# Gated cross-attention followed by a shared and routed expert feed-forward

A Trainium2 kernel in raw Bass, and a series of changes to it. Each change is traced through the code, then its result is given.

The kernel pipelines 32 tiles of 128 tokens through normalisation, cross-attention, a shared feed-forward and top-4 routing over 32 experts. `token_steps` unrolls the first and last groups of four steps and runs the rest in a `Fori`, and `tile_at` gives each stage its tile by lag. Routed rows are then worked off as `MT` = 160 blocks of 128 rows: Pool gathers them, PE, ACT and DVE compute the expert, and Pool adds the result into `out`. SP keeps two experts' weights in the two slots of `ew13` and `ew2`, refilled when `ed_made` shows that the old expert's blocks are done. All ordering between engines is by explicit semaphores such as `base1_ready`, `ew_loaded` and `ed_made`.

## The inputs

The reference program's inputs, by name, type and shape:

~~~text
x: float32 [8, 512, 512]
ctx_1024: float32 [8, 64, 256]
mask_BxS2_bf1: bool [8, 64]
g_xattn: float32 [1]
g_ffn: float32 [1]
L0_xattn_Wq: float32 [512, 2048]
L0_xattn_Wk: float32 [256, 1024]
L0_xattn_Wv: float32 [256, 1024]
L0_xattn_Wo: float32 [2048, 512]
L0_ffn_norm_w: float32 [512]
L0_ffn_gate_w: float32 [32, 512]
L0_ffn_w13: float32 [32, 512, 512]
L0_ffn_w2: float32 [32, 256, 512]
L0_ffn_shared_gate_w: float32 [512, 256]
L0_ffn_shared_up_w: float32 [512, 256]
L0_ffn_shared_down_w: float32 [256, 512]
~~~

## The kernel

This version passes the check below. Parts that the changes do not touch are left out, as marked.

~~~python
import concourse.bass as bass
from concourse import mybir
from contextlib import ExitStack
F32 = mybir.dt.float32
F32R = mybir.dt.float32r
BF16 = mybir.dt.bfloat16
I32 = mybir.dt.int32
U32 = mybir.dt.uint32
U8 = mybir.dt.uint8
ALU = mybir.AluOpType
ACT = mybir.ActivationFunctionType
AX_X = mybir.AxisListType.X
P = 128
B, T, D = 8, 512, 512
S, DV = 64, 256
H, G, DH = 16, 8, 128
E, K, I = 32, 4, 256
N = B * T
TILES = N // P
TPB = T // P
DC = D // P
IC = I // P
HS = H * S
HC = HS // P
CAP = 2 * N * K // E
BLK = N // P
PADBLK = E * BLK
MT = N * K // P + E
MTP = 2 * P
SCALE = float(DH) ** -0.5
LN_EPS, RMS_EPS = 1e-5, 1e-6
SQUASH = 1e30
ARENA = 128 * 1024
def ap(t, offset, dims):
    return bass.AP(tensor=t[:].tensor, offset=offset, ap=dims)
class Count:
    def __init__(self, eng, sem):
        self.eng, self.sem, self.n = eng, sem, 0
    def done(self, ins):
        self.n += 1
        ins.then_inc(self.sem, 1)
        self.eng.wait_ge(self.sem, self.n)
    def restart(self):
        if self.n:
            self.eng.wait_ge(self.sem, self.n)
            self.eng.sem_inc(self.sem, -self.n)
            self.n = 0
def wait(eng, sem, value):
    if not isinstance(value, int) or value > 0:
        eng.wait_ge(sem, value)
def token_steps(eng, body, counts=()):
    for j in range(TPB):
        body(0, j)
    for c in counts:
        c.restart()
    with eng.Fori(1, B) as beta:
        for j in range(TPB):
            body(beta, j)
        for c in counts:
            c.restart()
    for j in range(TPB):
        body(B, j)
def tile_at(beta, j, lag):
    t = TPB * beta + (j - lag)
    if isinstance(t, int) and not 0 <= t < TILES:
        return None
    return t
def batch_of(beta, j, lag):
    return beta + (j - lag) // TPB
def flamingo(nc, x, ctx, mask, g_xattn, g_ffn, wq, wk, wv, wo, norm_w, gate_w, w13, w2, sg, su, sdn, out):
    es = ExitStack()
    nc.disable_value_cache = True
    with es:
        base = (nc.sbuf_base + 31) // 32 * 32
        es.enter_context(nc.sbuf_tensor("arena", [P, ARENA // 4], F32))
        KB = 1024
        def at(name, shape, dt, kb):
            return nc.alloc_sbuf_tensor_at(name, shape, dt, offset=base + int(kb * KB))
        def sb(name, shape, dt=F32):
            return es.enter_context(nc.sbuf_tensor(name, shape, dt))
        def dram(name, shape, dt=F32):
            return nc.dram_tensor(name, shape, dt, kind="Internal").ap()
        def sem(name):
            return es.enter_context(nc.semaphore(name))
# ... lines 85 to 171 left out
        bank = [es.enter_context(nc.psum_tensor(f"bank{i}", [P, 512], F32)) for i in range(8)]
# ... lines 173 to 196 left out
        attn_made, x2_ready, ln2_ready, hs_ready, hn_ready, h_ready = (
            sem("attn_made"), sem("x2_ready"), sem("ln2_ready"), sem("hs_ready"), sem("hn_ready"), sem("h_ready"))
        base1_ready, h_stored = sem("base1_ready"), sem("h_stored")
        ht_made, ht_hi, ht_split = sem("ht_made"), sem("ht_hi"), sem("ht_split")
        logits_made, logits_kept, gu_made, tanh_ready, act_ready = (
            sem("logits_made"), sem("logits_kept"), sem("gu_made"), sem("tanh_ready"), sem("act_ready"))
        at_made, at_hi, at_split = sem("at_made"), sem("at_hi"), sem("at_split")
        down_made, base_ready = sem("down_made"), sem("base_ready")
        base_stored = [sem("base_stored0"), sem("base_stored1")]
        pads_stored = sem("pads_stored")
        ranks_kept = sem("ranks_kept")
        chosen_ready, ranks_made, rw_shifted, rw_exp, rows_ready, slots_written = (
            sem("chosen_ready"), sem("ranks_made"), sem("rw_shifted"), sem("rw_exp"), sem("rows_ready"),
            sem("slots_written"))
        tix_ready, blocks_loaded, rec4_ready, rec4_turned, tables_ready = (
            sem("tix_ready"), sem("blocks_loaded"), sem("rec4_ready"), sem("rec4_turned"), sem("tables_ready"))
        ew_loaded = sem("ew_loaded")
        eg_made = sem("eg_made")
        hg_loaded = [sem(f"hg_loaded{i}") for i in range(4)]
        et_made, et_copied, egu_made, eth_made, eact_made = (
            sem("et_made"), sem("et_copied"), sem("egu_made"), sem("eth_made"), sem("eact_made"))
        eat_made, eat_copied, ed_made, ey_ready, y_added = (
            sem("eat_made"), sem("eat_copied"), sem("ed_made"), sem("ey_ready"), sem("y_added"))
        def plain_wait(eng, sem, value):
            value = value if isinstance(value, int) else eng.snap(value)
            eng.wait_ge(consts_made, 2)
            eng.wait_ge(sem, value)
        x_rows = x.rearrange("b t d -> (b t) d")
        wq_rows = wq.rearrange("(c p) n -> c p n", p=P)
        def m_place(hl, h):
            e = h % 2
            return ap(m_st, hl * B * HS + (h // 2) * 2 * S + e * S,
                      [[2 * B * HS, P], [2 * HS, B // 2], [HS + (S if e == 0 else -S), 2], [1, S]])
        def valid(n):
            return not isinstance(n, int) or 0 <= n < MT
        def expert_steps(eng, body):
            for v in range(8):
                body(v, v % 4)
            with eng.Fori(2, MT // 4) as i:
                for j in range(4):
                    body(4 * i + j, j)
            for j in range(2):
                body(MT + j, j)
        block = es.enter_context(nc.Block())
        @block.sync
        def _(sp):
# ... lines 243 to 254 left out
            def load_group(g, q):
                for dst, src in ((wkg, wk), (wvg, wv)):
                    sp.dma_start(dst[:, q], src.rearrange("(c p) (g n) -> g p c n", p=P, n=DH)[bass.ds(g, 1)].rearrange(
                        "o p c n -> p (o c) n")).then_inc(gw_loaded[q], 16)
                sp.dma_start(wog[:, q], wo.rearrange("(g e p) n -> g p e n", e=2, p=P)[bass.ds(g, 1)].rearrange(
                    "o p e n -> p (o e) n")).then_inc(gw_loaded[q], 16)
            def store_group(g, q):
                sp.wait_ge(vw_split, (B) * g + B)
                for hl in range(2):
                    for odd in range(2):
                        for half in range(2):
                            row = vw_dram[:, :, hl].rearrange("(p q) r g n -> q r p g n", q=2)[
                                half ^ odd, half * S:half * S + S]
                            sp.dma_start(row[:, :, bass.ds(g, 1), :].rearrange("r p o n -> r (p o) n"),
                                         vw_st[half * S:half * S + S, q, hl, odd].bitcast(F32)).then_inc(vw_stored[q], 16)
# ... lines 270 to 302 left out
            def load_mw(b):
                q = b % 2
                sp.dma_start(m_sb[:, bass.ds(q, 1)].bitcast(F32).rearrange("p o h c n -> p (o h) c n"),
                             m_dram[bass.ds(b, 1)].rearrange("o p h c n -> p (o h) c n")).then_inc(mw_loaded, 16)
                sp.dma_start(vw_sb[:, bass.ds(q, 1)].bitcast(F32).rearrange("p o h g n -> p (o h) g n"),
                             vw_dram[bass.ds(b, 1)].rearrange("o p h g n -> p (o h) g n")).then_inc(mw_loaded, 16)
            sp.wait_ge(shared_split, 2)
            sp.wait_ge(gate_turned, 1)
# ... lines 311 to 314 left out
            def step(beta, j):
                t = tile_at(beta, j, -1)
                if t is not None:
                    wait(sp, x2_ready, t - 3)
                    sp.dma_start(x_sb[:, (j + 1) % 4], x_rows[bass.ds(t * P, P)]).then_inc(x_loaded[(j + 1) % 4], 16)
                t = tile_at(beta, j, 3)
                if t is not None:
                    sp.wait_ge(h_ready, t + 1)
                    sp.dma_start(h_dram[bass.ds(t * P, P)], h_sb[:]).then_inc(h_stored, 16)
                t = tile_at(beta, j, 4)
                if t is not None:
                    sp.wait_ge(base_ready, t + 1)
                    sp.dma_start(out[bass.ds(t * P, P)], base_sb[:, j % 2]).then_inc(base_stored[j % 2], 16)
            for j in range(TPB):
                step(0, j)
# ... lines 330 to 332 left out
                    if j == 1:
                        sp.wait_ge(attn_made, beta * TPB)
                        sp.wait_ge(mw_loaded, beta * 32 + 32)
                        load_mw(beta + 1)
            for beta in (B - 1, B):
                for j in range(TPB):
                    step(beta, j)
            sp.wait_ge(attn_made, TILES)
            def load_expert(e, q):
                sp.dma_start(ew13[:, q], w13[bass.ds(e, 1)].rearrange("o (c p) n -> p (o c) n", p=P)).then_inc(ew_loaded, 16)
                sp.dma_start(ew2[:, q], w2[bass.ds(e, 1)].rearrange("o (c p) n -> p (o c) n", p=P)).then_inc(ew_loaded, 16)
            for e in range(2):
                if e:
                    sp.wait_ge(ew_loaded, 32 * e)
                load_expert(e, e)
            sp.wait_ge(tables_ready, 2)
            with sp.Fori(1, E // 2) as i:
                for q in range(2):
                    last = sp.value_load(end_i[0:1, bass.ds(2 * i + (q - 2), 1)], min_val=1, max_val=MT + 1)
                    sp.wait_ge(ew_loaded, 64 * i + 32 * q)
                    sp.wait_ge(ed_made, last)
                    load_expert(2 * i + q, q)
        @block.gpsimd
        def _(pool):
            own = Count(pool, pool_step)
            own.done(pool.memset(ident[:], 0.0))
            own.done(pool.affine_select(out=ident[:], in_=ident[:], compare_op=ALU.not_equal, fill=1.0, base=0,
                                        pattern=[[-1, P]], channel_multiplier=1))
            pool.iota(iota_e[:], pattern=[[1, E]], base=0, channel_multiplier=0,
                      allow_small_or_imprecise_dtypes=True).then_inc(ident_made, 1)
            own.done(pool.memset(prob[:], 0.0))
            pool.iota(ap(prob, 0, [[HS, P], [2, P]]), pattern=[[1, P]], base=N, channel_multiplier=0,
                      allow_small_or_imprecise_dtypes=True).then_inc(consts_made, 1)
            own.done(pool.memset(ones[:], 1.0))
            own.done(pool.affine_select(out=row0[:], in_=ones[:], compare_op=ALU.is_equal, fill=0.0, base=0,
                                        pattern=[[0, P]], channel_multiplier=1))
            own.done(pool.affine_select(out=tri[:], in_=ones[:], compare_op=ALU.is_gt, fill=0.0, base=0,
                                        pattern=[[1, P]], channel_multiplier=-1))
            own.done(pool.iota(iota_p[:], pattern=[[0, 1]], base=0, channel_multiplier=1,
                               allow_small_or_imprecise_dtypes=True))
            own.done(pool.iota(tokid[:], pattern=[[P, TPB]], base=0, channel_multiplier=1,
                               allow_small_or_imprecise_dtypes=True))
            pool.iota(carry[:, TPB, :], pattern=[[N, E]], base=0, channel_multiplier=0,
                      allow_small_or_imprecise_dtypes=True).then_inc(consts_made, 1)
            pool.wait_ge(slots_cleared, 32)
            def scatter(tiles, b):
                plain_wait(pool, rows_ready, b + 1)
                for jt in tiles:
                    for k in range(K):
                        pool.indirect_dma_start(
                            out=slot_dram, out_offset=bass.IndirectOffsetOnAxis(ap=row_i[:, jt, k:k + 1], axis=0),
                            in_=rec[:, jt, k, :], in_offset=None).then_inc(slots_written, 16)
            own.done(pool.memset(half_power[:], -0.5))
            own.done(pool.memset(gx[:, 4:5], 1.0))
            pool.wait_ge(tanh_made, 1)
            def step(beta, j):
                t = tile_at(beta, j, 3)
                if t is not None:
                    pool.wait_ge(var2_ready, t + 1)
# ... lines 392 to 402 left out
                if t is not None:
                    pool.wait_ge(hs_ready, t + 1)
                    wait(pool, base_stored[(j - 3) % 2], beta * 32 + 16 * ((j - 3) // 2))
                    pool.tensor_tensor(base_sb[:, (j - 3) % 2], x2[:], hs[:], ALU.add).then_inc(base1_ready, 1)
                t = tile_at(beta, j, 0)
                if t is not None:
                    pool.wait_ge(var1_ready, t + 1)
                    own.done(pool.tensor_tensor(st1[:, 12:13], st1[:, 8:9], half_power[:, 0:1], ALU.pow))
                    pool.tensor_scalar(st1[:, 13:14], st1[:, 12:13], st1[:, 6:7], -1.0, ALU.mult, ALU.mult).then_inc(
                        ln1_ready, 1)
                if j == 3 and not (isinstance(beta, int) and beta == 0):
                    scatter(range(TPB), beta - 1)
            token_steps(pool, step, [own])
            pool.wait_ge(tix_ready, 1)
            pool.wait_ge(slots_written, 16 * K * TILES)
            slot_blocks = slot_dram.rearrange("(n s) w -> n (s w)", s=P)
            for hf in range(2):
                pool.indirect_dma_start(out=blocks[:, hf], out_offset=None, in_=slot_blocks,
                                        in_offset=bass.IndirectOffsetOnAxis(ap=tix[:, hf, 0:1], axis=0)).then_inc(
                    blocks_loaded, 16)
                pool.indirect_dma_start(out=id1023[:, hf], out_offset=None, in_=slot_dram,
                                        in_offset=bass.IndirectOffsetOnAxis(ap=tix[:, hf, 1:2], axis=0)).then_inc(
                    blocks_loaded, 16)
            pool.wait_ge(tables_ready, 2)
            pool.wait_ge(h_stored, 16 * TILES)
            for q in range(2):
                pool.wait_ge(base_stored[q], 16 * TILES // 2)
            pool.wait_ge(pads_stored, 16)
            def gather(n, q):
                wait(pool, et_made, n - 3)
                own.done(pool.tensor_copy(src4[:, q:q + 1], src_i[:, bass.ds(n, 1)]))
                pool.indirect_dma_start(out=hg[:, q], out_offset=None, in_=h_dram,
                                        in_offset=bass.IndirectOffsetOnAxis(ap=src4[:, q:q + 1], axis=0)).then_inc(
                    hg_loaded[q], 16)
            def add_out(n, q):
                wait(pool, y_added, 16 * n)
                pool.wait_ge(ey_ready, n + 1)
                own.done(pool.tensor_copy(dst1[:], dst_i[:, bass.ds(n, 1)]))
                pool.indirect_dma_start(out=out, out_offset=bass.IndirectOffsetOnAxis(ap=dst1[:], axis=0),
                                        in_=ey[:, q], in_offset=None, compute_op=ALU.add).then_inc(y_added, 16)
            for n in range(4):
                gather(n, n)
            own.restart()
            with pool.Fori(0, MT // 4 - 1) as i:
                for q in range(4):
                    add_out(4 * i + q, q)
                    gather(4 * i + (q + 4), q)
                own.restart()
            for n in range(MT - 4, MT):
                add_out(n, n % 4)
            pool.wait_ge(y_added, 16 * MT)
        @block.scalar
        def _(act):
            copy = ACT.Copy
            act.wait_ge(small_loaded, 16 * 9)
            act.activation(gx[:, 2:4], gx[:, 0:2], ACT.Tanh).then_inc(tanh_made, 1)
            for c in range(2):
                act.wait_ge(ctx_turned, c + 1)
                act.activation(ctxt[:, c], bank[c][:], copy).then_inc(ctx_copied, 1)
            def group(g, q):
                act.wait_ge(kv_made, 2 * g + 1)
                act.activation(kt[:, bass.ds(g, 1)].rearrange("p o n -> p (o n)"), bank[0][:], copy, scale=SCALE).then_inc(kv_copied, 1)
                act.wait_ge(kv_made, 2 * g + 2)
                wait(act, vw_made, B * g)
                act.activation(vt[:, 0], bank[1][:], copy).then_inc(kv_copied, 1)
                act.activation(vt[:, 1].rearrange("k (p q s) -> k p q s", q=2, s=S),
                               ap(bank[1], S, [[512, P], [2 * S, B // 2], [-S, 2], [1, S]]), copy).then_inc(kv_copied, 1)
                if not (isinstance(g, int) and g < 2):
                    act.wait_ge(vw_stored[q], 64 * (g - q))
                for n in range(B):
# ... lines 473 to 484 left out
            def m_block(c):
                for h4 in range(H // 4):
                    act.wait_ge(wq_turned, (H // 4) * c + (h4 + 1))
                    wait(act, m_made, H * (c - 1) + 4 * h4 + 4)
                    act.activation(wqt[:, h4 * 512:(h4 + 1) * 512], bank[h4 % 2][:], copy).then_inc(wq_copied, 1)
                    for h in range(4 * h4, 4 * h4 + 4):
                        if h == 0:
                            wait(act, m_stored, 32 * c)
                        act.wait_ge(m_made, H * c + (h + 1))
                        act.activation(m_place(0, h), bank[2 + h % 4][:].rearrange("p (a q s) -> p a q s", q=2, s=S),
                                       copy).then_inc(m_hi, 1)
            for c in range(DC):
                m_block(c)
            def step(beta, j):
                t = tile_at(beta, j, 4)
                if t is not None:
                    act.wait_ge(at_made, t + 1)
                    act.activation(sactt[:, 0], ps_t[0][:, 0:I], copy).then_inc(at_hi, 1)
                t = tile_at(beta, j, 3)
                if t is not None:
                    act.wait_ge(ln2_ready, t + 1)
                    wait(act, base1_ready, t)
                    act.activation(hs[:], x2[:], ACT.Identity, bias=st2[:, 18:19], scale=st2[:, 16:17]).then_inc(hs_ready, 1)
                    wait(act, h_stored, 16 * t)
                    wait(act, ht_made, t)
                    act.activation(h_sb[:], x2[:], ACT.Identity, bias=st2[:, 19:20], scale=st2[:, 17:18]).then_inc(
                        hn_ready, 1)
                if j == 3 and not (isinstance(beta, int) and beta == 0):
                    act.wait_ge(rw_shifted, beta)
                    act.activation(posn[:], posn[:], ACT.Exp)
                    act.activation(rw[:, 0], rw[:, 0], ACT.Exp).then_inc(rw_exp, 1)
                t = tile_at(beta, j, 0)
                if t is not None:
                    act.wait_ge(ln1_ready, t + 1)
                    wait(act, xt_made, t)
                    act.activation(xn[:], x_sb[:, j], ACT.Identity, bias=st1[:, 13:14], scale=st1[:, 12:13]).then_inc(
                        xn_ready, 1)
                t = tile_at(beta, j, 3)
                if t is not None:
                    act.wait_ge(ht_made, t + 1)
                    act.activation(ht[:, 0], ps_t[2][:], copy).then_inc(ht_hi, 1)
                t = tile_at(beta, j, 2)
                if t is not None:
# ... lines 528 to 540 left out
                if t is not None:
                    act.wait_ge(shifted, t + 1)
                    act.activation(prob[:], prob[:], ACT.Exp).then_inc(exp_made, 1)
            token_steps(act, step)
            def expert_step(v, j):
                if valid(v - 2):
                    act.wait_ge(eat_made, v - 2 + 1)
                    act.activation(eactt[:, j % 2], bank[3][:, 0:I], copy).then_inc(eat_copied, 1)
                if valid(v):
                    act.wait_ge(et_made, v + 1)
                    act.activation(hgt[:, j % 2], bank[2][:], copy).then_inc(et_copied, 1)
                if valid(v - 1):
                    act.wait_ge(egu_made, v - 1 + 1)
                    wait(act, eact_made, v - 2)
                    act.activation(eth[:, (j - 1) % 2], bank[6 + (j - 1) % 2][:, 0:I], ACT.Tanh, scale=0.5).then_inc(
                        eth_made, 1)
            expert_steps(act, expert_step)
        @block.tensor
        def _(pe):
            SPLIT = ((0, 0), (1, 0), (0, 1))
# ... lines 561 to 585 left out
            def turn(c, h4):
                pe.wait_ge(wq_loaded[c % 2], 16 * (c // 2 + 1))
                for h in range(4 * h4, 4 * h4 + 4):
                    mm = pe.transpose(bank[h4 % 2][:, (h % 4) * P:(h % 4) * P + P], wqc[:, c % 2, h * P:h * P + P], ident[:])
                mm.then_inc(wq_turned, 1)
# ... lines 591 to 611 left out
            def scores(t, half, q):
                first = True
                for c in range(DC):
                    for a, m in SPLIT:
                        pe.matmul(ps_s[half][:], xnt[:, a, c * P:c * P + P],
                                  m_sb[:, bass.ds(q, 1), m, c, half * 512:half * 512 + 512].rearrange("p o n -> p (o n)"),
                                  start=first, stop=False)
                        first = False
            def step(beta, j):
# ... lines 621 to 631 left out
                if td is not None:
                    pe.wait_ge(at_split, td + 1)
                    pe.wait_ge(x2_ready, min(td + 2, TILES) if isinstance(td, int) else td + 2)
                    first = True
                    for c in range(IC):
# ... lines 637 to 690 left out
                if tp is not None:
# ... lines 692 to 694 left out
                    for half in range(2):
                        pe.wait_ge(pt_split, 2 * tp + (half + 1))
                        for c in range(4 * half, 4 * half + 4):
                            for a, m in SPLIT:
                                mm = pe.matmul(ps_od[:], pt[:, a, c * P:c * P + P],
                                               vw_sb[:, bass.ds(bp % 2, 1), m, c].rearrange("p o n -> p (o n)"),
                                               start=first, stop=(c == HC - 1 and (a, m) == SPLIT[-1]))
                                first = False
                    mm.then_inc(attn_made, 1)
                if th is not None:
                    pe.wait_ge(act_ready, th + 1)
                    for c in range(IC):
                        mm = pe.transpose(ps_t[0][:, c * P:c * P + P], sact[:, c * P:c * P + P], ident[:])
                    mm.then_inc(at_made, 1)
            token_steps(pe, step)
            for hf in range(2):
                pe.wait_ge(rec4_ready, hf + 1)
                for r in range(4):
                    mm = pe.transpose(bank[2 + hf][:, r * P:r * P + P], rec4[:, hf, r], ident[:])
                mm.then_inc(rec4_turned, 1)
            pe.wait_ge(tables_ready, 2)
            pe.sem_inc(ed_made, 1)
            def expert_step(v, j):
                if valid(v - 1):
                    n = v - 1
                    e = pe.value_load(exp_i[0:1, bass.ds(n, 1)], min_val=0, max_val=E - 1)
                    pe.wait_ge(ew_loaded, e * 32 + 32)
                    pe.wait_ge(et_copied, n + 1)
                    wait(pe, eact_made, n - 1)
                    q = e % 2
                    for c in range(DC):
                        mm = pe.matmul(bank[6 + (j - 1) % 2][:], hgt[:, (j - 1) % 2, c * P:c * P + P],
                                       ew13[:, bass.ds(q, 1), c].rearrange("p o n -> p (o n)"),
                                       start=c == 0, stop=c == DC - 1)
                    mm.then_inc(egu_made, 1)
                if valid(v - 2):
                    pe.wait_ge(eact_made, v - 2 + 1)
                    for c in range(IC):
                        mm = pe.transpose(bank[3][:, c * P:c * P + P], eact[:, j % 2, c * P:c * P + P], ident[:])
                    mm.then_inc(eat_made, 1)
                if valid(v):
                    pe.wait_ge(hg_loaded[j], 4 * v + (16 - 4 * j))
                    for c in range(DC):
                        mm = pe.transpose(bank[2][:, c * P:c * P + P], hg[:, j, c * P:c * P + P], ident[:])
                    mm.then_inc(et_made, 1)
                if valid(v - 2):
                    n = v - 2
                    pe.wait_ge(eat_copied, n + 1)
                    wait(pe, ey_ready, n - 1)
                    e = pe.value_load(exp_i[0:1, bass.ds(n, 1)], min_val=0, max_val=E - 1)
                    q = e % 2
                    for c in range(IC):
                        mm = pe.matmul(bank[j % 2][:], eactt[:, j % 2, c * P:c * P + P],
                                       ew2[:, bass.ds(q, 1), c].rearrange("p o n -> p (o n)"),
                                       start=c == 0, stop=c == IC - 1)
                    mm.then_inc(ed_made, 1)
            expert_steps(pe, expert_step)
        @block.vector
        def _(dve):
# ... lines 754 to 757 left out
            dve.tensor_copy(mask_ft[:], mask8c[:]).then_inc(masks_made, 1)
            ts(bias[:].rearrange("p b s -> p (b s)"), mask8[:], -1.0, SQUASH, ALU.add, ALU.mult).then_inc(masks_made, 1)
            dve.wait_ge(shared_loaded, 64)
            own.done(dve.tensor_copy(swg[:, 0], wst[:]))
# ... lines 762 to 765 left out
            def group(g, q):
                if not (isinstance(g, int) and g < 2):
                    dve.wait_ge(vw_stored[q], 64 * (g - q))
                for n in range(B):
                    dve.wait_ge(vw_hi, B * g + (n + 1))
                    stt(out=vw_st[:, q, 1, n % 2, n // 2], in0=bank[2 + n % 4][:],
                        scalar=mask_ft[:, n % 2, n // 2:n // 2 + 1],
                        in1=f(vw_st[:, q, 0, n % 2, n // 2]), op0=ALU.mult, op1=ALU.subtract).then_inc(vw_split, 1)
# ... lines 774 to 791 left out
            def step(beta, j):
# ... lines 793 to 798 left out
                if t is not None:
                    dve.wait_ge(attn_made, t + 1)
                    wait(dve, base1_ready, t)
                    wait(dve, hn_ready, t)
                    stt(out=x2[:], in0=ps_od[:], scalar=gx[:, 2:3], in1=x_sb[:, (j - 3) % 4], op0=ALU.mult,
                        op1=ALU.add).then_inc(x2_ready, 1)
                    dve.wait_ge(x2_ready, t + 1)
                    own.done(dve.bn_stats(st2[:, 0:6], x2[:]))
                    own.done(dve.bn_aggr(st2[:, 6:8], st2[:, 0:6]))
                    ts(st2[:, 8:9], st2[:, 7:8], LN_EPS, None, ALU.add)
                    ts(st2[:, 9:10], st2[:, 7:8], 1.0 + RMS_EPS, LN_EPS * RMS_EPS, ALU.mult, ALU.add).then_inc(var2_ready, 1)
                t = tile_at(beta, j, 2)
                if t is not None:
                    dve.wait_ge(exp_made, t + 1)
                    own.done(dve.tensor_reduce(mx[:, 1, :], prob[:].rearrange("p (h s) -> p h s", s=S), AX_X, ALU.add))
                    wait(dve, probs_ready, t)
                    dve.reciprocal(mx[:, 2, :], mx[:, 1, :]).then_inc(rinv_made, 1)
                t = tile_at(beta, j, 3)
                if t is not None:
                    dve.wait_ge(hn_ready, t + 1)
                    tt(h_sb[:], h_sb[:], normw[:], ALU.mult).then_inc(h_ready, 1)
                t = tile_at(beta, j, 4)
                if t is not None:
                    dve.wait_ge(down_made, t + 1)
                    if isinstance(t, int) and t == TILES - 1:
                        dve.wait_ge(base1_ready, TILES)
                    stt(out=base_sb[:, j % 2], in0=ps_od[:], scalar=gx[:, 3:4], in1=base_sb[:, j % 2], op0=ALU.mult,
                        op1=ALU.add).then_inc(base_ready, 1)
                t = tile_at(beta, j, 0)
                if t is not None:
                    dve.wait_ge(x_loaded[j], 16 * beta + 16)
                    wait(dve, xn_ready, t)
                    own.done(dve.bn_stats(st1[:, 0:6], x_sb[:, j]))
                    own.done(dve.bn_aggr(st1[:, 6:8], st1[:, 0:6]))
                    ts(st1[:, 8:9], st1[:, 7:8], LN_EPS, None, ALU.add).then_inc(var1_ready, 1)
                t = tile_at(beta, j, 3)
                if t is not None:
                    dve.wait_ge(ht_hi, t + 1)
                    tt(ht[:, 1], ps_t[2][:], f(ht[:, 0]), ALU.subtract).then_inc(ht_split, 1)
                if j == 3 and not prologue:
                    dve.wait_ge(ranks_made, beta)
                    dve.tensor_copy(ranks[:], ps_l[:, P:3 * P]).then_inc(ranks_kept, 1)
                t = tile_at(beta, j, 2)
                if t is not None:
                    for half in range(2):
                        dve.wait_ge(pt_hi, 2 * t + (half + 1))
                        tt(pt[:, 1, half * 512:half * 512 + 512], ps_t[half][:], f(pt[:, 0, half * 512:half * 512 + 512]),
                           ALU.subtract).then_inc(pt_split, 1)
                if j == 3 and not prologue:
                    routing_rows(beta)
                t = tile_at(beta, j, 3)
# ... lines 850 to 880 left out
            def routing_choices(beta):
                wait(dve, logits_kept, TPB * beta)
                dve.tensor_copy(idxf[:], idx8[:, :, 0:K])
                tt(posn[:], logit[:, 0], top8[:, :, 0:1].to_broadcast([P, TPB, E]), ALU.subtract)
                tt(rw[:, 0], top8[:, :, 0:K], top8[:, :, 0:1].to_broadcast([P, TPB, K]), ALU.subtract).then_inc(
                    rw_shifted, 1)
                dve.wait_ge(rw_shifted, beta)
                own.done(tt(onehot[:], iota_e[:].unsqueeze(1).unsqueeze(1).to_broadcast([P, TPB, K, E]),
                            idxf[:].unsqueeze(3).to_broadcast([P, TPB, K, E]), ALU.is_equal))
                with nc.allow_low_precision(reason="sums of at most one 1"):
                    dve.tensor_reduce(chosen[:], onehot[:].rearrange("p t k e -> p t e k"), AX_X, ALU.add).then_inc(
                        chosen_ready, 1)
            def routing_rows(beta):
                dve.wait_ge(rw_exp, beta)
                own.done(dve.tensor_reduce(rws[:, 0], posn[:], AX_X, ALU.add))
                own.done(dve.reciprocal(rws[:, 1], rws[:, 0]))
                own.done(tt(rw[:, 1], rw[:, 0], rws[:, 1].unsqueeze(2).to_broadcast([P, TPB, K]), ALU.mult))
                own.done(dve.tensor_reduce(rws[:, 2], rw[:, 1], AX_X, ALU.add))
                own.done(dve.reciprocal(rws[:, 3], rws[:, 2]))
                wait(dve, slots_written, (beta - 1) * (16 * K * TPB))
                tt(rec[:, :, :, 1], rw[:, 1], rws[:, 3].unsqueeze(2).to_broadcast([P, TPB, K]), ALU.mult)
                dve.tensor_copy(rec[:, :, :, 0], tokid[:].unsqueeze(2).to_broadcast([P, TPB, K]))
                dve.wait_ge(ranks_kept, beta)
                own.done(dve.tensor_copy(carry[:, 0], carry[:, TPB]))
                ts(tokid[:], tokid[:], float(T), None, ALU.add)
                for i in range(TPB):
                    own.done(tt(carry[:, i + 1], carry[:, i], ranks[:, P + i * E:P + i * E + E], ALU.add))
                own.done(tt(posn[:], ranks[:, 0:P].rearrange("p (t e) -> p t e", e=E), carry[:, 0:TPB], ALU.add))
                ranked = logit[:, 1]
                for k in range(K):
                    own.done(tt(ranked, onehot[:, :, k], posn[:], ALU.mult))
                    own.done(dve.tensor_reduce(rw[:, 2, :, k], ranked, AX_X, ALU.add))
                dve.tensor_copy(row_i[:], rw[:, 2]).then_inc(rows_ready, 1)
            token_steps(dve, step, [own])
            dve.wait_ge(attn_made, TILES)
            own.done(stt(out=cnt[:, 0], in0=iota_e[:], scalar=-float(N), in1=carry[:, TPB], op0=ALU.mult, op1=ALU.add))
            own.done(ts(cnt_i[:, 0], cnt[:, 0], float(P - 1), None, ALU.add))
            own.done(dve.tensor_single_scalar(cnt_i[:, 1], cnt_i[:, 0], 7, ALU.arith_shift_right))
            own.done(dve.tensor_copy(cnt[:, 1], cnt_i[:, 1]))
            own.done(dve.memset(cnt[:, 2], 1.0))
            own.done(dve.tensor_tensor_scan(cnt[:, 3], cnt[:, 2], cnt[:, 1], 0.0, ALU.mult, ALU.add))
            own.done(ts(end_i[:], cnt[:, 3], 1.0, None, ALU.add))
            for hf in range(2):
                me = tsm[:, hf]
                own.done(ts(me[:, 0:1], iota_p[:], float(P * hf), None, ALU.add))
                own.done(ts(tcmp[:, hf, 0], cnt[:, 3], me[:, 0:1], None, ALU.is_le))
                own.done(dve.tensor_reduce(me[:, 1:2], tcmp[:, hf, 0], AX_X, ALU.add))
                own.done(tt(tcmp[:, hf, 1], tcmp[:, hf, 0], cnt[:, 3], ALU.mult))
                own.done(dve.tensor_reduce(me[:, 2:3], tcmp[:, hf, 1], AX_X, ALU.max))
                own.done(tt(me[:, 3:4], me[:, 0:1], me[:, 2:3], ALU.subtract))
                own.done(ts(me[:, 4:5], me[:, 1:2], float(BLK), me[:, 3:4], ALU.mult, ALU.add))
                own.done(ts(me[:, 5:6], me[:, 4:5], float(PADBLK), None, ALU.min))
                own.done(ts(me[:, 6:7], me[:, 1:2], float(N), float(CAP - 1), ALU.mult, ALU.add))
                own.done(ts(me[:, 7:8], me[:, 6:7], float(PADBLK * P + P - 1), None, ALU.min))
                own.done(ts(me[:, 8:9], me[:, 3:4], float(CAP // P), None, ALU.is_ge))
                own.done(ts(me[:, 9:10], me[:, 1:2], float(E - 1), None, ALU.min))
                own.done(dve.tensor_copy(tix[:, hf, 0:1], me[:, 5:6]))
                ins = dve.tensor_copy(tix[:, hf, 1:2], me[:, 7:8])
# ... lines 939 to 942 left out
            for hf in range(2):
# ... lines 944 to 948 left out
                own.done(tt(rec4[:, hf, 1], ids, rec4[:, hf, 1], ALU.subtract))
                own.done(ts(rec4[:, hf, 1], rec4[:, hf, 1], float(N - 1), None, ALU.min))
                own.done(ts(rec4[:, hf, 2], ws, gx[:, 3:4], 0.5, ALU.mult, ALU.mult))
                dve.tensor_copy(rec4[:, hf, 3], me[:, 9:10].to_broadcast([P, P])).then_inc(rec4_ready, 1)
            for hf in range(2):
                dve.wait_ge(rec4_turned, hf + 1)
                cut = slice(hf * P, hf * P + P)
                dve.tensor_copy(dst_i[:, cut], bank[2 + hf][:, 0:P])
                dve.tensor_copy(src_i[:, cut], bank[2 + hf][:, P:2 * P])
                dve.tensor_copy(wcol[:, cut], bank[2 + hf][:, 2 * P:3 * P])
                dve.tensor_copy(exp_i[:, cut], bank[2 + hf][:, 3 * P:4 * P]).then_inc(tables_ready, 1)
            def expert_step(v, j):
                if valid(v - 1):
                    n = v - 1
                    q = (j - 1) % 2
                    dve.wait_ge(eth_made, n + 1)
                    wait(dve, eat_made, n - 1)
                    stt(out=eact[:, q], in0=eth[:, q], scalar=1.0, in1=bank[6 + q][:, 0:I], op0=ALU.add,
                        op1=ALU.mult).then_inc(eg_made, 1)
                    dve.wait_ge(eg_made, n + 1)
                    stt(out=eact[:, q], in0=eact[:, q], scalar=wcol[:, bass.ds(n, 1)], in1=bank[6 + q][:, I:2 * I],
                        op0=ALU.mult, op1=ALU.mult).then_inc(eact_made, 1)
                if valid(v - 2):
                    n = v - 2
                    dve.wait_ge(ed_made, n + 2)
                    wait(dve, y_added, 16 * (n - 3))
                    dve.tensor_copy(ey[:, (j - 2) % 4], bank[j % 2][:]).then_inc(ey_ready, 1)
            expert_steps(dve, expert_step)
_INS = ["x", "ctx_1024", "mask_BxS2_bf1", "g_xattn", "g_ffn", "L0_xattn_Wq", "L0_xattn_Wk", "L0_xattn_Wv",
        "L0_xattn_Wo", "L0_ffn_norm_w", "L0_ffn_gate_w", "L0_ffn_w13", "L0_ffn_w2", "L0_ffn_shared_gate_w",
        "L0_ffn_shared_up_w", "L0_ffn_shared_down_w"]
def kernel(**inputs):
    import numpy as _np
    import concourse.bacc as _bacc
    from concourse import mybir as _mybir
    from concourse.bass_utils import run_bass_kernel_spmd as _run
    nc = _bacc.Bacc("TRN2", target_bir_lowering=False, num_devices=1)
    arrays, args = {}, []
    for name in _INS:
# ... lines 988 to 991 left out
        args.append(nc.dram_tensor(f"in_{name}_dram", a.shape, _mybir.dt.from_np(a.dtype), kind="ExternalInput").ap())
    args.append(nc.dram_tensor("out_0_dram", (N + P, D), _mybir.dt.float32, kind="ExternalOutput").ap())
# ... lines 994 to 997 left out
~~~

## The check

Each version is built for the chip and then run in the instruction-level simulator with its race detector on. The run must end, and the outputs must be finite and agree with the reference within bounds. A version can fail by a data race (a PSUM bank conflict among them), a semaphore race, a deadlock, NaN or inf, wrong values, a read of memory that it has not written, or a refusal by the build. The simulator fills memory that was never written with NaN and refuses most reads of bytes that still belong to an earlier tile.

## Change 1, to the kernel above

~~~diff
--- before.py
+++ after.py
@@ -211,7 +211,7 @@
         tix_ready, blocks_loaded, rec4_ready, rec4_turned, tables_ready = (
             sem("tix_ready"), sem("blocks_loaded"), sem("rec4_ready"), sem("rec4_turned"), sem("tables_ready"))
         ew_loaded = sem("ew_loaded")
-        eg_made = sem("eg_made")
+        src_copied, dst_copied, eg_made = sem("src_copied"), sem("dst_copied"), sem("eg_made")
         hg_loaded = [sem(f"hg_loaded{i}") for i in range(4)]
         et_made, et_copied, egu_made, eth_made, eact_made = (
             sem("et_made"), sem("et_copied"), sem("egu_made"), sem("eth_made"), sem("eact_made"))
@@ -348,9 +348,9 @@
             sp.wait_ge(tables_ready, 2)
             with sp.Fori(1, E // 2) as i:
                 for q in range(2):
-                    last = sp.value_load(end_i[0:1, bass.ds(2 * i + (q - 2), 1)], min_val=1, max_val=MT + 1)
+                    last = sp.value_load(end_i[0:1, bass.ds(2 * i + (q - 2), 1)], min_val=0, max_val=MT)
+                    sp.wait_ge(ed_made, last)
                     sp.wait_ge(ew_loaded, 64 * i + 32 * q)
-                    sp.wait_ge(ed_made, last)
                     load_expert(2 * i + q, q)
         @block.gpsimd
         def _(pool):
@@ -430,24 +430,24 @@
             pool.wait_ge(pads_stored, 16)
             def gather(n, q):
                 wait(pool, et_made, n - 3)
-                own.done(pool.tensor_copy(src4[:, q:q + 1], src_i[:, bass.ds(n, 1)]))
+                pool.tensor_copy(src4[:, q:q + 1], src_i[:, bass.ds(n, 1)]).then_inc(src_copied, 1)
+                plain_wait(pool, src_copied, n + 1)
                 pool.indirect_dma_start(out=hg[:, q], out_offset=None, in_=h_dram,
                                         in_offset=bass.IndirectOffsetOnAxis(ap=src4[:, q:q + 1], axis=0)).then_inc(
                     hg_loaded[q], 16)
             def add_out(n, q):
                 wait(pool, y_added, 16 * n)
+                pool.tensor_copy(dst1[:], dst_i[:, bass.ds(n, 1)]).then_inc(dst_copied, 1)
                 pool.wait_ge(ey_ready, n + 1)
-                own.done(pool.tensor_copy(dst1[:], dst_i[:, bass.ds(n, 1)]))
+                plain_wait(pool, dst_copied, n + 1)
                 pool.indirect_dma_start(out=out, out_offset=bass.IndirectOffsetOnAxis(ap=dst1[:], axis=0),
                                         in_=ey[:, q], in_offset=None, compute_op=ALU.add).then_inc(y_added, 16)
             for n in range(4):
                 gather(n, n)
-            own.restart()
             with pool.Fori(0, MT // 4 - 1) as i:
                 for q in range(4):
                     add_out(4 * i + q, q)
                     gather(4 * i + (q + 4), q)
-                own.restart()
             for n in range(MT - 4, MT):
                 add_out(n, n % 4)
             pool.wait_ge(y_added, 16 * MT)
@@ -509,10 +509,10 @@
                     wait(act, ht_made, t)
                     act.activation(h_sb[:], x2[:], ACT.Identity, bias=st2[:, 19:20], scale=st2[:, 17:18]).then_inc(
                         hn_ready, 1)
-                if j == 3 and not (isinstance(beta, int) and beta == 0):
-                    act.wait_ge(rw_shifted, beta)
-                    act.activation(posn[:], posn[:], ACT.Exp)
-                    act.activation(rw[:, 0], rw[:, 0], ACT.Exp).then_inc(rw_exp, 1)
+                    if j == 3:
+                        act.wait_ge(rw_shifted, beta)
+                        act.activation(posn[:], posn[:], ACT.Exp)
+                        act.activation(rw[:, 0], rw[:, 0], ACT.Exp).then_inc(rw_exp, 1)
                 t = tile_at(beta, j, 0)
                 if t is not None:
                     act.wait_ge(ln1_ready, t + 1)
@@ -713,7 +713,6 @@
                     mm = pe.transpose(bank[2 + hf][:, r * P:r * P + P], rec4[:, hf, r], ident[:])
                 mm.then_inc(rec4_turned, 1)
             pe.wait_ge(tables_ready, 2)
-            pe.sem_inc(ed_made, 1)
             def expert_step(v, j):
                 if valid(v - 1):
                     n = v - 1
@@ -820,8 +819,6 @@
                 t = tile_at(beta, j, 4)
                 if t is not None:
                     dve.wait_ge(down_made, t + 1)
-                    if isinstance(t, int) and t == TILES - 1:
-                        dve.wait_ge(base1_ready, TILES)
                     stt(out=base_sb[:, j % 2], in0=ps_od[:], scalar=gx[:, 3:4], in1=base_sb[:, j % 2], op0=ALU.mult,
                         op1=ALU.add).then_inc(base_ready, 1)
                 t = tile_at(beta, j, 0)
@@ -919,7 +916,7 @@
             own.done(dve.tensor_copy(cnt[:, 1], cnt_i[:, 1]))
             own.done(dve.memset(cnt[:, 2], 1.0))
             own.done(dve.tensor_tensor_scan(cnt[:, 3], cnt[:, 2], cnt[:, 1], 0.0, ALU.mult, ALU.add))
-            own.done(ts(end_i[:], cnt[:, 3], 1.0, None, ALU.add))
+            own.done(dve.tensor_copy(end_i[:], cnt[:, 3]))
             for hf in range(2):
                 me = tsm[:, hf]
                 own.done(ts(me[:, 0:1], iota_p[:], float(P * hf), None, ALU.add))
@@ -970,7 +967,7 @@
                         op0=ALU.mult, op1=ALU.mult).then_inc(eact_made, 1)
                 if valid(v - 2):
                     n = v - 2
-                    dve.wait_ge(ed_made, n + 2)
+                    dve.wait_ge(ed_made, n + 1)
                     wait(dve, y_added, 16 * (n - 3))
                     dve.tensor_copy(ey[:, (j - 2) % 4], bank[j % 2][:]).then_inc(ey_ready, 1)
             expert_steps(dve, expert_step)
~~~

The change gives the `src4` and `dst1` copies their own semaphores, removes the head start of `ed_made`, swaps two SP waits, drops a `base1_ready` wait and moves the routing Exp pair under the tile guard. Two things are to be checked: whether the Exp pair runs once per batch on `posn` and `rw` already shifted, and whether the last `base_sb` update still follows Pool's write.

The Exp pair now stands under `t = tile_at(beta, j, 3)`, where its old guard excluded `beta == 0`. `token_steps` calls `body(0, 3)`; there t = 4 * 0 + (3 - 3) = 0, so the pair runs. `act.wait_ge(rw_shifted, beta)` asks for 0 and holds nothing back. DVE's shift in `routing_choices` writes `posn` from the logits of four tiles, behind `wait(dve, logits_kept, TPB * beta)`. ACT makes `h_sb` for tile 1 only in `body(1, 0)`, behind this pair in its own program, so the first batch's shift cannot have run and `posn` is read unwritten. At `beta` = 8 the tile is 32 and `tile_at` returns None, so the last batch gets no Exp.

The last `base_sb` update is a second fault. It belongs to tile 31 in step (8, 3), where the lag-3 tile is None, so DVE's latest `wait(dve, base1_ready, t)` asked for 31 and Pool's write is the 32nd. That step ends the token loop; the `posn` read comes in its fourth step and is met first.

Verdict: it reads memory that it has not written, or goes out of bounds.

Result: the version read memory that it had not written, or went out of bounds.

~~~text
RuntimeError: Attempt to read data for sbuf tensor posn (id: 82) accessed memory that's uninitialized
~~~

## Change 2, to the kernel above

~~~diff
--- before.py
+++ after.py
@@ -919,7 +919,7 @@
             own.done(dve.tensor_copy(cnt[:, 1], cnt_i[:, 1]))
             own.done(dve.memset(cnt[:, 2], 1.0))
             own.done(dve.tensor_tensor_scan(cnt[:, 3], cnt[:, 2], cnt[:, 1], 0.0, ALU.mult, ALU.add))
-            own.done(ts(end_i[:], cnt[:, 3], 1.0, None, ALU.add))
+            own.done(dve.tensor_copy(end_i[:], cnt[:, 3]))
             for hf in range(2):
                 me = tsm[:, hf]
                 own.done(ts(me[:, 0:1], iota_p[:], float(P * hf), None, ALU.add))
~~~

The change fills `end_i` with a plain copy of the running block count in `cnt[:, 3]` instead of that count plus one. Two things are to be checked: whether SP's wait on `ed_made` for `last` still covers every matmul that reads the weight slot `load_expert` refills, and whether every value loaded from `end_i` lies within `min_val=1` and `max_val=MT + 1`.

PE runs `pe.sem_inc(ed_made, 1)` before the expert steps and then adds 1 with the last down matmul of each block, so `ed_made` reads n + 2 once block n is done. For expert e, SP loads `end_i` at e - 2. That entry is now C, the running block count, so the blocks of experts up to e - 2 are 0 to C - 1. A count of C arrives after block C - 2.

In `expert_step`, block C - 1 has its down matmul in step v = C + 1, one step after block C - 2's. `load_expert(2 * i + q, q)` can therefore write `ew2[:, q]` while PE has yet to read expert e - 2 from that slot. The `ew_loaded` waits PE passes by then are for experts up to e - 1, so they do not order that read against expert e's write.

For the bounds, index 29 is the last loaded; (16384 + 30 * 127) / 128 gives at most 157, below `MT + 1`. The lower bound of 1 now needs expert 0 to own a block. The `ew2` slot is read and rewritten unordered.

Verdict: it fails with a data race.

Result: the version failed with a data race.

~~~text
RaceCondition: Single-core race (core 0)
READ(ew2_63) without proper synchronization with prior op WRITE(ew2_63) that updates ew_loaded to 96, but this READ only waited on ew_loaded >= 64. The prior op is SDMA packets on HWDGE queue of SP (qSPDynamicHW) engines 0,1,2,3,4,5,6,7,8,9,10,11,12,13,14,15 (#233 on engine 0).
Prior Instruction I-726 :  SP DMACopy out=[dt.float32@ew2_63_set:[[2048, 128], [512, 2], [1, 512]], R64[SP_bcreg0_lo:SP_bcreg0_hi]] in=[dt.float32@in_L0_ffn_w2_dram_set:R[SP_tmp_724][[512, 128], [65536, 2], [1, 512]], R64[SP_bcreg0_lo:SP_bcreg0_hi]] queue=qSPDynamicHW mode=Copy oob_is_err=True cce_op=AluOpType.bypass single_packet=False ant_dge_precooked=True  update:S[ew_loaded]+=16
[cut]
~~~

## Change 3, to the kernel above

This one passes the check and is taken as given; some later changes start from it.

~~~diff
--- before.py
+++ after.py
@@ -348,7 +348,7 @@
             sp.wait_ge(tables_ready, 2)
             with sp.Fori(1, E // 2) as i:
                 for q in range(2):
-                    last = sp.value_load(end_i[0:1, bass.ds(2 * i + (q - 2), 1)], min_val=1, max_val=MT + 1)
+                    last = sp.value_load(end_i[0:1, bass.ds(2 * i + (q - 2), 1)], min_val=0, max_val=MT)
                     sp.wait_ge(ew_loaded, 64 * i + 32 * q)
                     sp.wait_ge(ed_made, last)
                     load_expert(2 * i + q, q)
@@ -713,7 +713,6 @@
                     mm = pe.transpose(bank[2 + hf][:, r * P:r * P + P], rec4[:, hf, r], ident[:])
                 mm.then_inc(rec4_turned, 1)
             pe.wait_ge(tables_ready, 2)
-            pe.sem_inc(ed_made, 1)
             def expert_step(v, j):
                 if valid(v - 1):
                     n = v - 1
@@ -970,7 +969,7 @@
                         op0=ALU.mult, op1=ALU.mult).then_inc(eact_made, 1)
                 if valid(v - 2):
                     n = v - 2
-                    dve.wait_ge(ed_made, n + 2)
+                    dve.wait_ge(ed_made, n + 1)
                     wait(dve, y_added, 16 * (n - 3))
                     dve.tensor_copy(ey[:, (j - 2) % 4], bank[j % 2][:]).then_inc(ey_ready, 1)
             expert_steps(dve, expert_step)
~~~

## Change 4, on top of change 3

~~~diff
--- before.py
+++ after.py
@@ -713,6 +713,7 @@
                     mm = pe.transpose(bank[2 + hf][:, r * P:r * P + P], rec4[:, hf, r], ident[:])
                 mm.then_inc(rec4_turned, 1)
             pe.wait_ge(tables_ready, 2)
+            pe.sem_inc(ed_made, 1)
             def expert_step(v, j):
                 if valid(v - 1):
                     n = v - 1
@@ -819,8 +820,6 @@
                 t = tile_at(beta, j, 4)
                 if t is not None:
                     dve.wait_ge(down_made, t + 1)
-                    if isinstance(t, int) and t == TILES - 1:
-                        dve.wait_ge(base1_ready, TILES)
                     stt(out=base_sb[:, j % 2], in0=ps_od[:], scalar=gx[:, 3:4], in1=base_sb[:, j % 2], op0=ALU.mult,
                         op1=ALU.add).then_inc(base_ready, 1)
                 t = tile_at(beta, j, 0)
@@ -918,7 +917,7 @@
             own.done(dve.tensor_copy(cnt[:, 1], cnt_i[:, 1]))
             own.done(dve.memset(cnt[:, 2], 1.0))
             own.done(dve.tensor_tensor_scan(cnt[:, 3], cnt[:, 2], cnt[:, 1], 0.0, ALU.mult, ALU.add))
-            own.done(ts(end_i[:], cnt[:, 3], 1.0, None, ALU.add))
+            own.done(dve.tensor_copy(end_i[:], cnt[:, 3]))
             for hf in range(2):
                 me = tsm[:, hf]
                 own.done(ts(me[:, 0:1], iota_p[:], float(P * hf), None, ALU.add))
~~~

The change restores PE's initial increment of `ed_made`, makes `end_i` a plain copy of `cnt[:, 3]`, and removes DVE's last-tile wait on `base1_ready`. Two things are to be checked: whether the `ed_made` counts awaited by DVE and SP are reached only after the matmuls they guard, and whether Pool's last write of `base_sb` is ordered before DVE's update of it.

With the head start back, `ed_made` is 1 plus the finished blocks, so block n brings it to n + 2. DVE still waits for `n + 1`, which block n - 1 reaches, and may copy `bank[j % 2]` while block n accumulates there. SP's `last` is now C, reached after block C - 2, one block short. Both are faults, but PE's expert steps and SP's refills start only after `tables_ready`, which DVE signals behind `token_steps`.

Inside the token loop Pool writes `base_sb[:, (j - 3) % 2]` at lag 3 and signals `base1_ready`; DVE updates the same half at lag 4. For earlier tiles the same step's lag-3 part runs `wait(dve, base1_ready, t)` for the next tile and so covers Pool's write. For tile `TILES - 1` the next tile is None, and the latest such wait counts one write too few. `down_made` does not replace it: ACT writes `hs`, then `h_sb`, waiting only for earlier tiles' `h_stored` and `ht_made`, so the path to PE's down matmul runs on while Pool still adds `hs`. DVE's last read of `base_sb` is unordered against Pool's write.

Verdict: it fails with a data race.

Result: the version failed with a data race.

~~~text
RaceCondition: Single-core race (core 0)
READ(base_sb) without proper synchronization with prior op WRITE(base_sb) which is Pool instruction #354, but this READ is only synchronized with Pool instructions through #353.
Prior Instruction I-1050 :  PL TensorTensor wait:S[base_stored1]>=240 out=[dt.float32@base_sb_set+512:[[1024, 128], [1, 512]]] in=[dt.float32@x2_set:[[512, 128], [1, 512]], dt.float32@hs_set:[[512, 128], [1, 512]]] op=AluOpType.add  update:S[base1_ready]++1
[cut]
~~~

## Change 5, on top of change 3

~~~diff
--- before.py
+++ after.py
@@ -342,16 +342,15 @@
                 sp.dma_start(ew13[:, q], w13[bass.ds(e, 1)].rearrange("o (c p) n -> p (o c) n", p=P)).then_inc(ew_loaded, 16)
                 sp.dma_start(ew2[:, q], w2[bass.ds(e, 1)].rearrange("o (c p) n -> p (o c) n", p=P)).then_inc(ew_loaded, 16)
             for e in range(2):
-                if e:
-                    sp.wait_ge(ew_loaded, 32 * e)
                 load_expert(e, e)
+                sp.wait_ge(ew_loaded, 32 * (e + 1))
             sp.wait_ge(tables_ready, 2)
             with sp.Fori(1, E // 2) as i:
                 for q in range(2):
                     last = sp.value_load(end_i[0:1, bass.ds(2 * i + (q - 2), 1)], min_val=0, max_val=MT)
-                    sp.wait_ge(ew_loaded, 64 * i + 32 * q)
                     sp.wait_ge(ed_made, last)
                     load_expert(2 * i + q, q)
+                    sp.wait_ge(ew_loaded, 64 * i + 32 * (q + 1))
         @block.gpsimd
         def _(pool):
             own = Count(pool, pool_step)
@@ -376,7 +375,7 @@
                       allow_small_or_imprecise_dtypes=True).then_inc(consts_made, 1)
             pool.wait_ge(slots_cleared, 32)
             def scatter(tiles, b):
-                plain_wait(pool, rows_ready, b + 1)
+                pool.wait_ge(rows_ready, b + 1)
                 for jt in tiles:
                     for k in range(K):
                         pool.indirect_dma_start(
@@ -918,7 +917,7 @@
             own.done(dve.tensor_copy(cnt[:, 1], cnt_i[:, 1]))
             own.done(dve.memset(cnt[:, 2], 1.0))
             own.done(dve.tensor_tensor_scan(cnt[:, 3], cnt[:, 2], cnt[:, 1], 0.0, ALU.mult, ALU.add))
-            own.done(ts(end_i[:], cnt[:, 3], 1.0, None, ALU.add))
+            own.done(dve.tensor_copy(end_i[:], cnt[:, 3]))
             for hf in range(2):
                 me = tsm[:, hf]
                 own.done(ts(me[:, 0:1], iota_p[:], float(P * hf), None, ALU.add))
~~~

The change places SP's `ew_loaded` waits after each `load_expert`, lets `scatter` wait on `rows_ready` directly, and makes `end_i` a plain copy of `cnt[:, 3]`. Two things are to be checked: whether `ed_made` reaching `last` means that all blocks using the refilled slot are finished, and whether PE's `ew_loaded` threshold for expert `e` is reached only once that expert's weights have landed.

PE puts `then_inc(ed_made, 1)` on each block's last down matmul, counting from zero in the version this starts from. The Trainium skill's page "TensorE: Matmul & The Clock Gate" states that matmuls complete in program order, so a count of C means that blocks 0 to C - 1 have finished reading `ew13` and `ew2`. `end_i` now holds C itself, and `me[:, 1:2]` numbers a block by how many experts end at or below it, so experts up to e - 2 own exactly those blocks. Their weights are already loaded. In step v = C + 1 PE first waits for the weights of block C's expert; the starting version, which passes, waited for C + 1 and so needed block C finished before this load, which shows that this expert is loaded too. SP's wait for `last` can therefore be met, and it covers every reader of the slot.

`load_expert` adds 2 * 16 = 32, and SP now waits for 32 * (e + 1) before going on; in the loop 64 * i + 32 * (q + 1) is the same number. The skill's page "DMA: Bandwidth & Descriptors" says that only the full count shows landed data. One expert is in flight at a time, so PE's `e * 32 + 32` means expert e has landed. `scatter` still waits for `b + 1` on `rows_ready`, which follows DVE's writes of `rec` and `row_i`.

Verdict: it passes the check.

Result: the version passed the check.

## Change 6, on top of change 5

~~~diff
--- before.py
+++ after.py
@@ -712,6 +712,7 @@
                     mm = pe.transpose(bank[2 + hf][:, r * P:r * P + P], rec4[:, hf, r], ident[:])
                 mm.then_inc(rec4_turned, 1)
             pe.wait_ge(tables_ready, 2)
+            pe.sem_inc(ed_made, 1)
             def expert_step(v, j):
                 if valid(v - 1):
                     n = v - 1
@@ -917,7 +918,7 @@
             own.done(dve.tensor_copy(cnt[:, 1], cnt_i[:, 1]))
             own.done(dve.memset(cnt[:, 2], 1.0))
             own.done(dve.tensor_tensor_scan(cnt[:, 3], cnt[:, 2], cnt[:, 1], 0.0, ALU.mult, ALU.add))
-            own.done(dve.tensor_copy(end_i[:], cnt[:, 3]))
+            own.done(ts(end_i[:], cnt[:, 3], 1.0, None, ALU.add))
             for hf in range(2):
                 me = tsm[:, hf]
                 own.done(ts(me[:, 0:1], iota_p[:], float(P * hf), None, ALU.add))
@@ -968,7 +969,7 @@
                         op0=ALU.mult, op1=ALU.mult).then_inc(eact_made, 1)
                 if valid(v - 2):
                     n = v - 2
-                    dve.wait_ge(ed_made, n + 1)
+                    dve.wait_ge(ed_made, n + 2)
                     wait(dve, y_added, 16 * (n - 3))
                     dve.tensor_copy(ey[:, (j - 2) % 4], bank[j % 2][:]).then_inc(ey_ready, 1)
             expert_steps(dve, expert_step)
~~~

The change restores PE's initial increment of `ed_made`, the added one in `end_i` and DVE's wait for `n + 2`, leaving SP's `value_load` bounds as they are. Two things are to be checked: whether every wait on `ed_made` counts from the same starting value, and whether every `end_i` entry that SP loads lies within `min_val=0` and `max_val=MT`.

`pe.sem_inc(ed_made, 1)` stands ahead of `expert_steps`, so `ed_made` is 1 plus the finished blocks. DVE's `dve.wait_ge(ed_made, n + 2)` is met when block n's last down matmul has added its 1, and the largest wait, n = 159, needs 161 = 1 + 160. PE runs `valid(v - 2)` for v = 2 to 161, which gives the 160 increments. SP's `last` is C + 1, where C is the running block count through expert e - 2, so it is met after blocks 0 to C - 1. These use weights up to expert e - 2, already loaded, and are the readers of the slot to be refilled; the `ew_loaded` wait for block C, which PE meets ahead of block C - 1's down matmul, stands as in the starting version, where SP also waited for block C - 1. Both waiters carry the same added one.

The loaded indices are `2 * i + (q - 2)` with i from 1 to 15, hence 0 to 29. An entry is at least 0 + 1 = 1. Each of 30 experts rounds its rows up to blocks of 128, and there are 4096 * 4 = 16384 rows in all, so C is at most (16384 + 30 * 127) / 128, that is 157. The entry is at most 158, within 0 and `MT` = 160.

Verdict: it passes the check.

Result: the version passed the check.
